# A change to a kernel

A Trainium2 kernel in raw Bass. Each change is traced through the code before it is run; then its result is given, and at the end why.

## The inputs

The reference program's inputs, by name, type and shape:

~~~text
x: float32 [50000, 256]
src: int32 [25000]
dst: int32 [25000]
edge_attr_256: float32 [25000, 256]
edge_attr_64: float32 [25000, 64]
L0_gnn_W1: float32 [256, 256]
L0_gnn_b1: float32 [256]
L0_gnn_gamma: float32 [256]
L0_gnn_beta: float32 [256]
L0_gnn_W2: float32 [256, 256]
L0_gnn_b2: float32 [256]
L0_gnn_eps: float32 [1]
L1_gnn_u: float32 [64, 128]
L1_gnn_W1: float32 [448, 512]
L1_gnn_b1: float32 [512]
L1_gnn_W2: float32 [512, 256]
L1_gnn_b2: float32 [256]
L2_gnn_W: float32 [256, 256]
L2_gnn_attn_l: float32 [8, 32]
L2_gnn_attn_r: float32 [8, 32]
L3_gnn_W: float32 [256, 256]
L3_gnn_att_src: float32 [4, 64]
L3_gnn_att_dst: float32 [4, 64]
L3_gnn_bias: float32 [256]
~~~

## The kernel

This version passes the check below. Parts that the changes do not touch are left out, as marked.

~~~python
import concourse.bass as bass
from concourse import mybir
from contextlib import ExitStack
class Step:
    def __init__(self, s, b, n):
        self.s, self.b, self.n = s, b, n
    def plus(self, d):
        t = self.b + d
        return Step(self.s + d, t % 2, self.n + t // 2)
    def known(self):
        return isinstance(self.s, int)
def run_steps(eng, total, body, start=0, peel=2):
    first, last = (start + peel + 1) // 2, (start + total - 2) // 2
    for s in range(start, 2 * first):
        body(Step(s, s % 2, s // 2))
    with eng.Fori(first, last) as n:
        body(Step(2 * n, 0, n))
        body(Step(2 * n + 1, 1, n))
    for s in range(2 * last, start + total):
        body(Step(s, s % 2, s // 2))
def at(s):
    return Step(s, s % 2, s // 2)
class Beat:
    def __init__(self, s, i, m, period):
        self.s, self.i, self.m, self.period = s, i, m, period
    def plus(self, d):
        t = self.i + d
        return Beat(self.s + d, t % self.period, self.m + t // self.period, self.period)
    def known(self):
        return isinstance(self.s, int)
# ... lines 31 to 36 left out
def run_beats(eng, total, body, period, peel=4, tail=4, start=0):
    first, last = -(-(start + peel) // period), (start + total - tail) // period
    for s in range(start, period * first):
        body(beat(s, period))
    with eng.Fori(first, last) as m:
        for i in range(period):
            body(Beat(period * m + i, i, m, period))
    for s in range(period * last, start + total):
        body(beat(s, period))
def wait(eng, sem, value):
    if not isinstance(value, int) or value > 0:
        eng.wait_ge(sem, value)
def gnn_program(nc, x, src, dst, ea256, ea64,
                w1_0, b1_0, gamma_0, beta_0, w2_0, b2_0, eps_0,
                u_1, w1_1, b1_1, w2_1, b2_1,
# ... lines 52 to 56 left out
    P = 128
    N, D = x.shape
    E, DE = ea64.shape
    HID = w1_1.shape[1]
    H2, H3 = al_2.shape[0], as_3.shape[0]
    FH = D // P
    KH = HID // P
    J = 4
    STEP = P * J
# ... lines 66 to 68 left out
    NS = -(-N // STEP)
    NLAST = (N - (NS - 1) * STEP) // J
    ES = -(-E // STEP)
    ELAST = (E - (ES - 1) * STEP) // J
    assert (NS - 1) * STEP + NLAST * J == N and (ES - 1) * STEP + ELAST * J == E
# ... lines 74 to 79 left out
    TW0 = D + DE + 4
    AW = 16
    TW = D + AW
    SC, MC = D, D + AW // 2
    tab0 = nc.dram_tensor("tab0", [TROWS, TW0], F32).ap()
    tab = nc.dram_tensor("tab", [N, TW], F32).ap()
    h1_d = nc.dram_tensor("h1_d", [NS, P, FH, STEP], F32).ap()
    x2_d = nc.dram_tensor("x2_d", [N, D], F32).ap()
    x3_d = nc.dram_tensor("x3_d", [N, D], F32).ap()
    def node_view(t, k, cols=slice(None), start=0):
        if k.known() and k.s - start == NS - 1:
            a = t[(NS - 1) * STEP:N, cols].rearrange("(p j) d -> p j d", j=J)
            return a, NLAST
        a = t[0:(NS - 1) * STEP, cols].rearrange("(s p j) d -> s p j d", p=P, j=J)
        return a[k.s - start, :, :, :], P
    def live(k, total):
        return not (k.known() and k.s >= total)
    ctx = ExitStack()
    with ctx:
        def sb(name, shape, dt=F32):
            return ctx.enter_context(nc.sbuf_tensor(name, shape, dt))
        def sem(name):
            return ctx.enter_context(nc.semaphore(name))
        ident = sb("ident", [P, P])
        early = sb("early", [P, J * P])
        lower = early[:, (J - 1) * P:J * P]
        trash4 = sb("trash4", [P, J])
        trash = trash4[:, 0:1]
        zero = sb("zero", [P, 3 * TW0])
        blank = sb("blank", [P, J, TW])
# ... lines 110 to 116 stand in the diff
        Wn = sb("Wn", [P, FH, D + H3])
        colv = sb("colv", [P, 3, FH])
        b1col = sb("b1col", [P, KH])
        u0 = sb("u0", [P, 1])
        hbias = sb("hbias", [P, KH])
        b2a = sb("b2a", [P, D])
        b2b = sb("b2b", [P, D])
        bias3 = sb("bias3", [P, D])
        att = {2: sb("att2", [P, 2, D]), 3: sb("att3", [P, 2, D])}
        onepe = sb("onepe", [P, 1])
        expo = sb("expo", [P, J])
        lneps = sb("lneps", [P, J])
        hold = sb("hold", [P, 3])
        bnA = sb("bnA", [P, FH])
        bnB = sb("bnB", [P, FH])
        IDX = sb("IDX", [P, 3, C], I32)
        NEG = sb("NEG", [P, C])
        CT = sb("CT", [P, P])
        fixg = sb("fixg", [P, 1], I32)
        fixs = sb("fixs", [P, 1], I32)
        ARENA = 32 * 1024
        arena = sb("arena", [P, ARENA])
        cursor = [0]
        def take(shape, dt=F32, parts=P):
            n = 1
            for d in shape:
                n *= d
            n += n % 2
            a = arena[0:parts, cursor[0]:cursor[0] + n]
            cursor[0] += n
            assert cursor[0] <= ARENA, cursor[0]
            if dt != F32:
                a = a.bitcast(dt)
            if len(shape) > 1:
                names = "abcd"[:len(shape)]
                pat = " ".join(names)
                m = 1
                for d in shape:
                    m *= d
                a = a[:, 0:m].rearrange(f"p ({pat}) -> p {pat}", **{c: d for c, d in zip(names, shape)})
            return a
        def fresh():
            cursor[0] = 0
        psum = ctx.enter_context(nc.psum_tensor("psum", [P, 8, 512], F32))
        s_phase = sem("s_phase")
        s_c = {k: sem(f"s_c_{k}") for k in ("id", "w", "wg3", "blank", "misc", "prep", "fill0")}
        s_hold = [sem(f"s_hold{i}") for i in range(2)]
# ... lines 164 to 167 left out
        def barrier(eng, k):
            eng.drain().then_inc(s_phase, 1)
            eng.wait_ge(s_phase, 5 * k)
# ... lines 171 to 173 left out
        NX, NC = 4, 8
# ... lines 175 to 193 left out
        edge1 = {k: sem(f"e1_{k}") for k in
                 ("idx", "pad", "ones", "srcF", "srow", "same", "cnt", "far", "d", "sidx", "msg",
                  "csum", "comb", "scat", "prep", "row", "wt")}
        e1_ea = [sem(f"e1_ea{b}") for b in range(NX)]
        e1_xg = [sem(f"e1_xg{b}") for b in range(NX)]
        q = edge1
        PADROW = N + J * P
        NFILL = TROWS // (3 * P)
        def p1_sync(sp):
            sp.wait_ge(q["pad"], 2)
            for I, a in ((srcI, src), (dstI, dst)):
                sp.dma_start(I[:, 0:ES - 1, :], a[0:(ES - 1) * STEP].rearrange("(s p j) -> p s j", p=P, j=J)).then_inc(q["idx"], 16)
                sp.dma_start(I[0:ELAST, ES - 1, :], a[(ES - 1) * STEP:E].rearrange("(p j) -> p j", j=J)).then_inc(q["idx"], 16)
            sp.wait_ge(s_c["id"], 1)
            t0 = tab0.rearrange("(k p r) c -> k p (r c)", p=P, r=3)
            with sp.Fori(0, NFILL) as i:
                sp.dma_start(t0[i, :, :], zero[:, :]).then_inc(s_c["fill0"], 16)
        def p1_act_loads(act):
# ... lines 212 to 218 stand in the diff
                     (lda, w_3.rearrange("(f p) d -> p f d", p=P)),
                     (b2a[:, :], b2_0.rearrange("(a d) -> a d", a=1).to_broadcast([P, D])),
                     (b2b[:, :], b2_1.rearrange("(a d) -> a d", a=1).to_broadcast([P, D])),
                     (bias3[:, :], bias_3.rearrange("(a d) -> a d", a=1).to_broadcast([P, D])),
                     (onepe[:, :], eps_0.rearrange("(a d) -> a d", a=1).to_broadcast([P, 1])),
                     (u0[:, :], u_1[0, :].rearrange("(p a) -> p a", a=1))]
            for i, v in enumerate((b1_0, gamma_0, beta_0)):
                for f in range(FH):
                    loads.append((colv[:, i, f:f + 1], v[f * P:(f + 1) * P].rearrange("(p a) -> p a", a=1)))
            for k in range(KH):
                loads.append((b1col[:, k:k + 1], b1_1[k * P:(k + 1) * P].rearrange("(p a) -> p a", a=1)))
            for L, vs in ((2, (al_2, ar_2)), (3, (as_3, ad_3))):
                for i, v in enumerate(vs):
                    loads.append((att[L][:, i, :], v.rearrange("h d -> (h d)").rearrange("(a n) -> a n", a=1).to_broadcast([P, D])))
# ... lines 233 to 244 left out
        ea_v = ea256[0:(ES - 1) * STEP, :].rearrange("(s p j) d -> s p j d", p=P, j=J)
        ef_v = ea64[0:(ES - 1) * STEP, :].rearrange("(s p j) d -> s p j d", p=P, j=J)
        def p1_scalar(act):
            def load(k):
                b = k.slot(NX)
                wait(act, q["csum"], J * (k.s - NX + 1))
                if k.known() and k.s == ES - 1:
                    act.dma_start(eat[0:ELAST, b, :, :], ea256[(ES - 1) * STEP:E, :].rearrange("(p j) d -> p j d", j=J)).then_inc(e1_ea[b], 16)
                    act.dma_start(msg[0:ELAST, b, :, D:D + DE], ea64[(ES - 1) * STEP:E, :].rearrange("(p j) d -> p j d", j=J)).then_inc(e1_ea[b], 16)
                else:
                    act.dma_start(eat[:, b, :, :], ea_v[k.s, :, :, :]).then_inc(e1_ea[b], 16)
                    act.dma_start(msg[:, b, :, D:D + DE], ef_v[k.s, :, :, :]).then_inc(e1_ea[b], 16)
# ... lines 257 to 260 left out
            def body(k):
                if live(k.plus(NX - 1), ES):
                    load(k.plus(NX - 1))
                for j in range(J):
# ... lines 265 to 267 left out
                    act.activation(comb[:, k.slot(NC), j, :], psum[:, 2 + j, 0:TW0], ACT.Copy).then_inc(q["comb"], 1)
            run_beats(act, ES, body, NC, peel=NC)
            for f in range(FH):
                act.wait_ge(q["wt"], f + 1)
                act.activation(Wg[3][:, f, 0:D], psum[:, 4 + f, 0:D], ACT.Copy).then_inc(s_c["wg3"], 1)
            act.wait_ge(q["wt"], FH + KH)
            for k in range(KH):
                act.activation(hbias[:, k:k + 1], psum[:, 6, k:k + 1], ACT.Identity, bias=b1col[:, k:k + 1]).then_inc(s_c["misc"], 1)
# ... lines 276 to 278 left out
        def p1_gpsimd(pool):
# ... lines 280 to 289 left out
            pool.memset(ident[:, :], 0.0).then_inc(s_c["id"], 1)
            pool.memset(early[:, :], 1.0).then_inc(s_c["id"], 1)
            pool.wait_ge(s_c["id"], 3)
            pool.affine_select(out=ident[:, :], in_=ident[:, :], compare_op=ALU.not_equal, fill=1.0, base=0,
# ... lines 294 to 322 left out
        def p1_vector(v):
# ... lines 324 to 327 left out
            def first(k):
                wait(v, q["srow"], k.s - 1)
                wait(v, q["same"], J * (k.s - 1))
                v.tensor_scalar(srcF[:, k.slot(2), :], srcI[:, k.s, :], 0.0, None, ALU.add).then_inc(q["srcF"], 1)
            first(beat(0, NC))
            def body(k):
                b = k.slot(2)
                if live(k.plus(1), ES):
                    first(k.plus(1))
# ... lines 337 to 343 left out
                for j in range(J):
                    v.wait_ge(q["same"], J * k.s + j + 1)
                    v.tensor_tensor_reduce(out=junk[j], in0=same[:, b, j, 0:(j + 1) * P], in1=early[:, (J - 1 - j) * P:J * P], scale=1.0, scalar=0.0,
                                           op0=ALU.mult, op1=ALU.add, accum_out=cnt[:, j:j + 1]).then_inc(q["cnt"], 1)
                v.wait_ge(q["cnt"], J * (k.s + 1))
                v.wait_ge(q["far"], k.s + 1)
                v.scalar_tensor_tensor(out=fsd, in0=cnt, scalar=0.5, in1=far, op0=ALU.is_lt, op1=ALU.mult).then_inc(q["d"], 1)
# ... lines 351 to 355 left out
                v.tensor_tensor(out=msg[:, k.slot(NX), :, 0:D], in0=xg[:, k.slot(NX), :, :], in1=eat[:, k.slot(NX), :, :], op=ALU.mult).then_inc(q["msg"], 1)
# ... lines 357 to 395 left out
        def p1_tensor(pe):
            pe.wait_ge(s_c["id"], 8)
            def rows(k):
# ... lines 399 to 401 left out
                for j in range(J):
                    last = pe.matmul(psum[:, b, j * P:(j + 1) * P], srcF[:, b, j:j + 1].to_broadcast([P, P]), ident[:, :],
                                     start=True, stop=True)
                last.then_inc(q["srow"], 1)
            rows(beat(0, NC))
            def body(k):
# ... lines 408 to 410 left out
                for j in range(J):
                    wait(pe, q["comb"], J * (k.s - 1) + j + 1)
                    for i in range(j, J):
                        last = pe.matmul(psum[:, 2 + j, 0:TW0], same[:, k.slot(2), i, j * P:(j + 1) * P], msg[:, k.slot(NX), i, :],
                                         start=(i == j), stop=(i == J - 1))
                    last.then_inc(q["csum"], 1)
# ... lines 417 to 419 left out
            for f in range(FH):
                for g in range(FH):
                    last = pe.transpose(psum[:, 4 + f, g * P:(g + 1) * P], lda[:, g, f * P:(f + 1) * P], ident[:, :])
                last.then_inc(q["wt"], 1)
# ... lines 424 to 426 left out
            pe.matmul(psum[:, 7, 0:P], dF[:, C - 1:C].to_broadcast([P, P]), ident[:, :], start=True, stop=True).then_inc(q["row"], 1)
# ... lines 428 to 436 left out
        p2 = {k: sem(f"p2_{k}") for k in ("h", "tr", "hT", "mm", "h1", "st", "fin", "sq")}
        NB = 4
        n_x = [sem(f"rows_in{b}") for b in range(NB)]
        n_t = [sem(f"table_in{b}") for b in range(NB)]
        n_w = [sem(f"rows_out{b}") for b in range(NB)]
        USES = [(NS + NB - 1 - b) // NB for b in range(NB)]
        def p2_sync(sp):
            r = p2
            def store(k):
                sp.wait_ge(r["h1"], FH * (k.s + 1))
                sp.dma_start(h1_d[k.s, :, :, :], h1[:, k.slot(4), :, :]).then_inc(n_w[k.slot(4)], 16)
            def body(k):
# ... lines 449 to 454 left out
                if not (k.known() and k.s < 5):
                    store(k.plus(-5))
            run_beats(sp, NS, body, 4, peel=8)
            for s in range(NS - 5, NS):
                store(beat(s, 4))
            for b in range(4):
                sp.wait_ge(n_w[b], 16 * ((NS + 3 - b) // 4))
        def p2_vector(v):
            r = p2
            def h(k):
# ... lines 465 to 467 left out
                wait(v, r["tr"], k.s - 1)
                v.scalar_tensor_tensor(out=p2h[:, k.slot(2), :, :], in0=p2x[:, b, :, :], scalar=onepe[:, 0:1], in1=p2a[:, b, :, :],
                                       op0=ALU.mult, op1=ALU.add).then_inc(r["h"], 1)
            h(beat(0, 4))
            h(beat(1, 4))
            def body(k):
                if live(k.plus(2), NS):
                    h(k.plus(2))
                for g in range(FH):
                    v.wait_ge(r["h1"], FH * k.s + g + 1)
                    a = h1[:, k.slot(4), g, :]
                    if k.known() and k.s == NS - 1:
# ... lines 480 to 489 left out
            v.tensor_tensor(out=bnA[:, :], in0=tA[:, :, 0], in1=colv[:, 1, :], op=ALU.mult).then_inc(r["fin"], 1)
            v.wait_ge(r["fin"], FH + 2)
            v.tensor_tensor(out=bnB[:, :], in0=mvb[:, :, 0], in1=bnA[:, :], op=ALU.mult).then_inc(r["fin"], 1)
# ... lines 493 to 497 left out
        def p2_scalar(act):
            r = p2
            def evac(k):
                b = k.slot(2)
                act.wait_ge(r["tr"], k.s + 1)
                wait(act, r["mm"], FH * (k.s - 1))
                for f in range(FH):
                    act.activation(hT[:, b, f, :], psum[:, 2 * b + f, :], ACT.Copy).then_inc(r["hT"], 1)
            evac(beat(0, 4))
            def body(k):
                if live(k.plus(1), NS):
                    evac(k.plus(1))
                wait(act, n_w[k.slot(4)], 16 * k.turn(4))
                wait(act, r["st"], FH * (k.s - 3))
                for g in range(FH):
                    act.wait_ge(r["mm"], FH * k.s + g + 1)
                    act.activation(h1[:, k.slot(4), g, :], psum[:, 4 + 2 * k.slot(2) + g, :], ACT.Identity, bias=colv[:, 0, g:g + 1]).then_inc(r["h1"], 1)
            run_beats(act, NS, body, 4)
        def p2_tensor(pe):
            r = p2
            def tr(k):
                b = k.slot(2)
                pe.wait_ge(r["h"], k.s + 1)
                wait(pe, r["hT"], FH * (k.s - 1))
                for f in range(FH):
                    for j in range(J):
                        last = pe.transpose(psum[:, 2 * b + f, j * P:(j + 1) * P], p2h[:, b, j, f * P:(f + 1) * P], ident[:, :])
                last.then_inc(r["tr"], 1)
            tr(beat(0, 4))
            def body(k):
                b = k.slot(2)
                if live(k.plus(1), NS):
                    tr(k.plus(1))
                pe.wait_ge(r["hT"], FH * (k.s + 1))
                wait(pe, r["h1"], FH * (k.s - 1))
                for g in range(FH):
                    for f in range(FH):
                        last = pe.matmul(psum[:, 4 + 2 * b + g, :], W1a[:, f, g * P:(g + 1) * P], hT[:, b, f, :],
                                         start=(f == 0), stop=(f == FH - 1))
                    last.then_inc(r["mm"], 1)
            run_beats(pe, NS, body, 4)
        def linker(eng, sm, k, per_step):
            c = [0]
            def link(ins):
# ... lines 542 to 544 left out
                eng.wait_ge(sm, k.s * per_step + c[0])
            return link
        class Norm:
# ... lines 548 to 562 left out
            def rstd(self, pool, k):
                pool.wait_ge(self.s["mv"], J * (k.s + 1))
                pool.tensor_tensor(out=self.ve, in0=self.mv[:, :, 1], in1=lneps[:, :], op=ALU.add).then_inc(self.s["ve"], 1)
                wait(pool, self.s["y"], J * k.s)
                pool.wait_ge(self.s["ve"], k.s + 1)
                pool.tensor_tensor(out=self.rs, in0=self.ve, in1=expo[:, :], op=ALU.pow).then_inc(self.s["rs"], 1)
            def scale(self, v, k, r, y):
                v.wait_ge(self.s["rs"], k.s + 1)
                for j in range(J):
                    v.tensor_scalar(y[:, j, :], r[:, j, :], self.mv[:, j, 0:1], self.rs[:, j:j + 1],
                                    ALU.subtract, ALU.mult).then_inc(self.s["y"], 1)
        fresh()
        p3h = take([2, FH, STEP])
# ... lines 576 to 600 stand in the diff
            return psum[:, BB + j // 2, (j % 2) * D:(j % 2 + 1) * D]
        def p3_sync(sp):
            sp.wait_ge(s_c["blank"], 2)
            def store(k):
                sp.wait_ge(lnB.s["y"], J * (k.s + 1))
                a, n = node_view(x2_d, k)
                sp.dma_start(a, x2[0:n, k.b, :, :]).then_inc(p3_w[k.b], 16)
            def body(k):
                wait(sp, p3["y"], FH * (k.s - 1))
                sp.dma_start(p3h[:, k.b, :, :], h1_d[k.s, :, :, :]).then_inc(p3_h[k.b], 16)
                wait(sp, p3["rA"], 2 * (k.s - 1))
                a, n = node_view(x, k)
                sp.dma_start(p3x[0:n, k.b, :, :], a).then_inc(p3_x[k.b], 16)
                wait(sp, p3["em"], k.s - 1)
                a, n = node_view(tab0, k, slice(D, TW0))
# ... lines 616 to 625 stand in the diff
            sp.wait_ge(p3_fill, 16 * NS)
        def p3_gpsimd(pool):
            def xb(k):
                pool.wait_ge(p3_x[k.b], 16 * (k.n + 1))
                pool.tensor_tensor(out=p3x[:, k.b, :, :], in0=p3x[:, k.b, :, :],
                                   in1=b2a[:, :].rearrange("p (a d) -> p a d", a=1).to_broadcast([P, J, D]), op=ALU.add).then_inc(p3["xb"], 1)
            def x1_b(k):
                pool.wait_ge(lnA.s["y"], J * (k.s + 1))
# ... lines 634 to 651 stand in the diff
                wait(act, p3["mmA"], J * k.s)
# ... lines 653 to 680 stand in the diff
                v.tensor_scalar(rc, p3e[:, k.b, :, DE], 1.0, None, ALU.max).then_inc(p3["mx"], 1)
# ... lines 682 to 690 stand in the diff
                    v.tensor_tensor(out=rA[:, 2 * i:2 * i + 2, :], in0=psum[:, BA + i, :].rearrange("p (j d) -> p j d", j=2),
                                    in1=p3x[:, k.b, 2 * i:2 * i + 2, :], op=ALU.add).then_inc(p3["rA"], 1)
# ... lines 693 to 699 stand in the diff
                wait(v, p3_w[k.b], 16 * k.n)
                for i in range(2):
                    v.wait_ge(p3["mmB"], J * k.s + 2 * i + 2)
                    v.tensor_tensor(out=x1b[:, k.b, 2 * i:2 * i + 2, :], in0=psum[:, BB + i, :].rearrange("p (j d) -> p j d", j=2),
                                    in1=x1b[:, k.b, 2 * i:2 * i + 2, :], op=ALU.add).then_inc(p3["rB"], 1)
# ... lines 705 to 714 stand in the diff
            def mmA(k):
                pe.wait_ge(p3["y"], FH * (k.s + 1))
                wait(pe, p3["rA"], 2 * k.s)
                for j in range(J):
# ... lines 719 to 763 stand in the diff
        once = {k: sem(f"g_{k}") for k in ("zero", "end", "old", "mb", "zb", "mx", "mt", "z2", "wx", "f0", "tw", "wT", "car", "new", "fr", "fix")}
        edge2 = {k: sem(f"g_{k}") for k in
                 ("tr", "ev", "mm", "eL", "e", "q", "M", "d", "w", "sA", "s", "A", "B", "S")}
        NG = 4
        gs = [sem(f"g_g{b}") for b in range(NG)]
        sc = [sem(f"g_s{b}") for b in range(NG)]
        def edge_pass(L, xtab, H):
            fresh()
            HD = D // H
            xs = take([NG, J, D])
            xd = take([NG, J, D])
            xT = take([2, 4, P])
            row = take([NG, J, TW])
# ... lines 777 to 788 left out
            mx = take([H])
# ... lines 790 to 792 left out
            T = L - 1
# ... lines 794 to 799 left out
            def g_gpsimd(pool):
                pool.memset(row, 0.0).then_inc(r["zero"], 1)
                def gather(s):
                    wait(pool, r["tr"], J * (s - NG + 1))
# ... lines 804 to 824 left out
                pool.wait_ge(r["fr"], 3 * T)
                pool.wait_ge(r["new"], 3 * T)
                pool.indirect_dma_start(out=tab[:, :], out_offset=bass.IndirectOffsetOnAxis(ap=fixs[:, 0:1], axis=0),
                                        in_=newrow[:, :], in_offset=None, bounds_check=N - 1, oob_is_err=False).then_inc(r["fix"], 16)
                pool.wait_ge(r["fix"], 16 * T)
            def g_tensor(pe):
                def tr(k, j):
                    if j == 0:
                        pe.wait_ge(gs[k.slot(4)], 16 * 2 * J * (k.turn(4) + 1))
                    wait(pe, r["ev"], J * k.s + j - 1)
                    for i, a in enumerate((xs, xd)):
                        for f in range(FH):
                            last = pe.transpose(psum[:, j % 2, (2 * i + f) * P:(2 * i + f + 1) * P], a[:, k.slot(4), j, f * P:(f + 1) * P], ident[:, :])
                    last.then_inc(r["tr"], 1)
                def mm(k, j):
# ... lines 840 to 845 left out
                    for f in range(FH):
                        last = pe.matmul(o[:, D:D + H], xT[:, j % 2, 2 + f, :], Wg[L][:, f, D + H:D + 2 * H], start=False, stop=(f == FH - 1))
                    last.then_inc(r["mm"], 1)
                tr(beat(S0, 4), 0)
                def body(k):
                    for j in range(J):
                        if j + 1 < J:
                            tr(k, j + 1)
                        elif live(k.plus(1), S1):
                            tr(k.plus(1), 0)
                        mm(k, j)
                run_beats(pe, CS, body, 4, start=S0)
                pe.wait_ge(r["end"], T)
                for h in range(H):
                    last = pe.matmul(psum[:, h // 4, (h % 4) * P:(h % 4 + 1) * P], endrow[:, MC + h:MC + h + 1].to_broadcast([P, P]), ident[:, :],
                                     start=True, stop=True)
                last.then_inc(r["mb"], 1)
                pe.wait_ge(r["wx"], T)
                for h in range(H):
                    last = pe.transpose(psum[:, F0 + h // 4, (h % 4) * P:(h % 4 + 1) * P], zb[:, h, :], ident[:, :])
                last.then_inc(r["tw"], 1)
                pe.wait_ge(r["wT"], T)
                for h in range(H):
                    pe.matmul(psum[:, F0 + 2, h * HD:(h + 1) * HD], wT[:, h, :], endrow[:, h * HD:(h + 1) * HD], start=True, stop=True)
                for h in range(H):
                    last = pe.matmul(psum[:, F0 + 3, h:h + 1], wT[:, h, :], endrow[:, SC + h:SC + h + 1], start=True, stop=True)
                last.then_inc(r["car"], 1)
            def g_scalar(act):
                def ev(k, j):
                    act.wait_ge(r["tr"], J * k.s + j + 1)
                    wait(act, r["mm"], J * k.s + j - 1)
                    act.activation(xT[:, j % 2, :, :], psum[:, j % 2, :].rearrange("p (i n) -> p i n", n=P), ACT.Copy).then_inc(r["ev"], 1)
# ... lines 878 to 882 left out
                def body(k):
                    for j in range(1, J):
                        ev(k, j)
                    if live(k.plus(1), S1):
# ... lines 887 to 889 left out
                act.wait_ge(r["z2"], 2 * T)
                act.activation(zb, zb, ACT.Exp).then_inc(r["wx"], 1)
                act.activation(f0, mx, ACT.Exp).then_inc(r["f0"], 1)
                act.wait_ge(r["tw"], T)
                act.activation(wT, psum[:, F0:F0 + H // 4, :].rearrange("p a (h n) -> p (a h) n", n=P), ACT.Copy).then_inc(r["wT"], 1)
            def heads(a):
                return a.rearrange("p (h a) -> p h a", a=1).to_broadcast([P, H, HD])
            def g_vector(v):
                v.wait_ge(r["zero"], T)
                def body(k):
# ... lines 900 to 903 left out
                    v.tensor_scalar(eL, scores, SLOPE, None, ALU.mult).then_inc(r["eL"], 1)
# ... lines 905 to 918 left out
                    for j in range(J):
                        wait(v, r["s"], J * k.s + j)
                        v.tensor_tensor(out=tS[:, j, :], in0=prev(j, SC, SC + H), in1=ww[:, b, 0, j, :], op=ALU.mult).then_inc(r["sA"], 1)
                        v.wait_ge(r["sA"], J * k.s + j + 1)
                        v.tensor_tensor(out=row[:, c, j, SC:SC + H], in0=tS[:, j, :], in1=ww[:, b, 1, j, :], op=ALU.add).then_inc(r["s"], 1)
                    for j in range(J):
                        wait(v, r["S"], J * k.s + j)
                        v.tensor_tensor(out=row[:, c, j, 0:D].rearrange("p (h c) -> p h c", h=H),
                                        in0=prev(j, 0, D).rearrange("p (h c) -> p h c", h=H), in1=heads(ww[:, b, 0, j, :]), op=ALU.mult).then_inc(r["A"], 1)
                        v.tensor_tensor(out=tB[:, j % 2, :].rearrange("p (h c) -> p h c", h=H),
                                        in0=psum[:, F0 + j, 0:D].rearrange("p (h c) -> p h c", h=H), in1=heads(ww[:, b, 1, j, :]), op=ALU.mult).then_inc(r["B"], 1)
                        v.wait_ge(r["A"], J * k.s + j + 1)
                        v.wait_ge(r["B"], J * k.s + j + 1)
                        v.tensor_tensor(out=row[:, c, j, 0:D], in0=row[:, c, j, 0:D], in1=tB[:, j % 2, :], op=ALU.add).then_inc(r["S"], 1)
# ... lines 933 to 936 left out
                v.wait_ge(r["mb"], T)
                v.tensor_tensor(out=zb, in0=psum[:, 0:H // 4, :].rearrange("p a (h n) -> p (a h) n", n=P),
                                in1=CT[:, :].rearrange("p (a n) -> p a n", a=1).to_broadcast([P, H, P]), op=ALU.add).then_inc(r["zb"], 1)
                v.wait_ge(r["zb"], T)
                v.tensor_reduce(mx, zb, AXX, ALU.max).then_inc(r["mx"], 1)
                v.wait_ge(r["mx"], T)
                v.wait_ge(r["old"], 16 * T)
                v.tensor_tensor(out=mt, in0=mx, in1=oldrow[:, MC:MC + H], op=ALU.max).then_inc(r["mt"], 1)
                v.wait_ge(r["mt"], T)
                v.tensor_tensor(out=zb, in0=zb, in1=mt.rearrange("p (h a) -> p h a", a=1).to_broadcast([P, H, P]), op=ALU.subtract).then_inc(r["z2"], 1)
                v.tensor_tensor(out=mx, in0=oldrow[:, MC:MC + H], in1=mt, op=ALU.subtract).then_inc(r["z2"], 1)
                v.wait_ge(r["f0"], T)
                v.tensor_copy(newrow, endrow).then_inc(r["fr"], 1)
                v.wait_ge(r["fr"], 3 * T - 2)
                v.tensor_copy(newrow[:, MC:MC + H], mt).then_inc(r["new"], 1)
                v.tensor_tensor(out=newrow[:, 0:D].rearrange("p (h c) -> p h c", h=H),
                                in0=oldrow[:, 0:D].rearrange("p (h c) -> p h c", h=H), in1=heads(f0), op=ALU.mult).then_inc(r["new"], 1)
                v.tensor_tensor(out=newrow[:, SC:SC + H], in0=oldrow[:, SC:SC + H], in1=f0, op=ALU.mult).then_inc(r["new"], 1)
                v.wait_ge(r["new"], 3 * T)
                v.wait_ge(r["car"], T)
# ... lines 957 to 959 left out
        nodes = {k: sem(f"n_{k}") for k in ("small", "o", "mn", "ex", "elu", "r", "st", "mv", "ve", "rs", "nm", "y")}
        nodes3 = {k: sem(f"n3_{k}") for k in ("tr", "xT", "mm", "small", "d", "w", "cc", "oS", "ob", "oh")}
        def node_pass(L, xin, xout, H):
# ... lines 963 to 990 left out
            def slot_wait(eng, sems, k, extra):
                b = k.slot(NB)
                wait(eng, sems[b], 16 * (k.turn(NB) + Z4[b] + extra))
            def n_sync(sp):
                def store(k):
                    b = k.slot(NB)
                    sp.wait_ge(r["y"], J * (k.s + Z + 1))
                    a, n = node_view(xout, k)
                    sp.dma_start(a, y[0:n, b, :, :]).then_inc(n_w[b], 16)
# ... lines 1000 to 1014 left out
            def n_tensor(pe):
                def tr(k):
                    slot_wait(pe, n_x, k, 1)
                    wait(pe, r["xT"], FH * k.s)
                    for f in range(FH):
                        for j in range(J):
                            last = pe.transpose(psum[:, f, j * P:(j + 1) * P], xt[:, k.slot(NB), j, f * P:(f + 1) * P], ident[:, :])
                    last.then_inc(r["tr"], 1)
                def mm(k):
                    pe.wait_ge(r["xT"], FH * (k.s + 1))
                    wait(pe, r["oh"], k.s)
                    for j in range(J):
                        for f in range(FH):
                            last = pe.matmul(psum[:, 2 + j, 0:D + H], xT[:, f, j * P:(j + 1) * P], Wn[:, f, :], start=(f == 0), stop=(f == FH - 1))
                        last.then_inc(r["mm"], 1)
# ... lines 1030 to 1033 left out
            def relu_exp(act, k):
# ... lines 1035 to 1037 left out
                act.activation(ex[:, b, :, :], o[:, k.slot(NB), :, :], ACT.Relu, scale=-1.0).then_inc(r["mn"], 1)
                act.wait_ge(r["mn"], k.s + Z + 1)
                act.activation(ex[:, b, :, :], ex[:, b, :, :], ACT.Exp, scale=-1.0).then_inc(r["ex"], 1)
            def normed(act, k):
# ... lines 1042 to 1044 left out
                for j in range(J):
                    act.activation(y[:, k.slot(NB), j, :], rr[:, b, j, :], ACT.Identity, bias=nm[:, b, j:j + 1], scale=rsd[:, b, j:j + 1]).then_inc(r["y"], 1)
            def n_scalar(act):
                def evac(k):
                    act.wait_ge(r["tr"], k.s + 1)
                    wait(act, r["mm"], J * k.s)
                    for f in range(FH):
                        act.activation(xT[:, f, :], psum[:, f, :], ACT.Copy).then_inc(r["xT"], 1)
# ... lines 1053 to 1074 left out
            def rstd(pool, k):
                b = k.slot(2)
                pool.wait_ge(r["mv"], J * (k.s + Z + 1))
                pool.tensor_tensor(out=ve, in0=mv[:, b, :, 1], in1=lneps[:, :], op=ALU.add).then_inc(r["ve"], 1)
                wait(pool, r["y"], J * (k.s + Z - 1))
                pool.wait_ge(r["ve"], k.s + Z + 1)
                pool.tensor_tensor(out=rsd[:, b, :], in0=ve, in1=expo[:, :], op=ALU.pow).then_inc(r["rs"], 1)
            def n_gpsimd(pool):
                def weighted2(k):
                    pool.wait_ge(r["small"], 2 * (k.s + 1))
                    wait(pool, r["elu"], k.s - NB + 1)
                    pool.tensor_tensor(out=o[:, k.slot(NB), :, :].rearrange("p j (h c) -> p j h c", h=H), in0=tt[:, k.slot(NB), :, 0:D].rearrange("p j (h c) -> p j h c", h=H),
                                       in1=rs[:, k.slot(2), :, :].rearrange("p j (h a) -> p j h a", a=1).to_broadcast([P, J, H, HD]), op=ALU.mult).then_inc(r["o"], 1)
                def weighted3(k):
                    pool.wait_ge(r["cc"], k.s + 1)
                    wait(pool, r["o"], k.s + Z)
                    pool.tensor_tensor(out=oS.rearrange("p j (h c) -> p j h c", h=H), in0=tt[:, k.slot(NB), :, 0:D].rearrange("p j (h c) -> p j h c", h=H),
                                       in1=cc[:, k.slot(2), 0, :, :].rearrange("p j (h a) -> p j h a", a=1).to_broadcast([P, J, H, HD]), op=ALU.mult).then_inc(r["oS"], 1)
                    pool.wait_ge(r["oS"], k.s + 1)
                    pool.tensor_tensor(out=oS, in0=oS, in1=bias3[:, :].rearrange("p (a d) -> p a d", a=1).to_broadcast([P, J, D]), op=ALU.add).then_inc(r["ob"], 1)
# ... lines 1095 to 1105 left out
            def n_vector(v):
# ... lines 1107 to 1113 left out
                def factors3(k):
# ... lines 1115 to 1122 left out
                    v.scalar_tensor_tensor(out=es, in0=loops, scalar=SLOPE, in1=l1, op0=ALU.mult, op1=ALU.max).then_inc(r["small"], 1)
# ... lines 1124 to 1129 left out
                def shares3(k):
# ... lines 1131 to 1134 left out
                    v.tensor_tensor(out=t1, in0=s, in1=ww[:, 0, :, :], op=ALU.mult).then_inc(r["small"], 1)
# ... lines 1136 to 1141 left out
                    v.tensor_tensor(out=cc[:, b, :, :, :].rearrange("p i j h -> p i (j h)"), in0=ww.rearrange("p i j h -> p i (j h)"),
                                    in1=den.rearrange("p (a j) h -> p a (j h)", a=1).to_broadcast([P, 2, J * H]), op=ALU.mult).then_inc(r["cc"], 1)
                    v.wait_ge(r["cc"], k.s + 1)
                    wait(v, r["elu"], k.s + Z - NB + 1)
                    v.tensor_tensor(out=o[:, k.slot(NB), :, :].rearrange("p j (h c) -> p j h c", h=H), in0=psum[:, 2:2 + J, 0:D].rearrange("p j (h c) -> p j h c", h=H),
                                    in1=cc[:, b, 1, :, :].rearrange("p j (h a) -> p j h a", a=1).to_broadcast([P, J, H, HD]), op=ALU.mult).then_inc(r["oh"], 1)
                def shift(k):
                    b = k.slot(2)
                    v.wait_ge(r["rs"], k.s + Z + 1)
                    v.scalar_tensor_tensor(out=nm[:, b, :], in0=mv[:, b, :, 0], scalar=-1.0, in1=rsd[:, b, :], op0=ALU.mult, op1=ALU.mult).then_inc(r["nm"], 1)
# ... lines 1152 to 1233 left out
~~~

## The check

Each version is built for the chip and then run in the instruction-level simulator with its race detector on. The run must end, and the outputs must be finite and agree with the reference within bounds. A version can fail by a data race, a semaphore race, a deadlock, NaN or inf, wrong values, a read of memory that it has not written, or a refusal by the build. The simulator fills memory that was never written with NaN and refuses most reads of bytes that still belong to an earlier tile.

## Change 1, to the kernel above

~~~diff
--- before.py
+++ after.py
@@ -110,7 +110,7 @@
         W1a = sb("W1a", [P, FH, D])
         W2a = sb("W2a", [P, FH, D])
         W1b = sb("W1b", [P, FH, HID])
-        W1e = sb("W1e", [DE, HID])
+        W1e = sb("W1e", [P, HID])
         W1u = sb("W1u", [P, HID])
         W2b = sb("W2b", [P, KH, D])
         Wg = {2: sb("Wg2", [P, FH, D + 2 * H2]), 3: sb("Wg3", [P, FH, D + 2 * H3])}
@@ -212,7 +212,8 @@
             loads = [(W1a[:, :, :], w1_0.rearrange("(f p) d -> p f d", p=P)),
                      (W2a[:, :, :], w2_0.rearrange("(f p) d -> p f d", p=P)),
                      (W1b[:, :, :], w1_1[0:D, :].rearrange("(f p) d -> p f d", p=P)),
-                     (W1e[:, :], w1_1[D:D + DE, :]),
+                     (W1e[0:DE, :], w1_1[D:D + DE, :]),
+                     (W1e[DE:P, :], w1_1[D:D + DE, :]),
                      (W1u[:, :], w1_1[D + DE:D + DE + P, :]),
                      (W2b[:, :, :], w2_1.rearrange("(f p) d -> p f d", p=P)),
                      (Wg[2][:, :, 0:D], w_2.rearrange("(f p) d -> p f d", p=P)),
@@ -576,25 +577,26 @@
         p3y = take([FH, STEP])
         p3x = take([2, J, D])
         p3e = take([2, J, DE + 4])
-        em = take([J, DE])
+        em = take([J, 2, DE])
         rc = take([J])
         rA = take([J, D])
         x1 = take([2, J, D])
         x1b = take([2, J, D])
         x1T = take([FH, STEP])
-        eT = take([STEP], parts=DE)
+        eT = take([STEP])
         hid = take([KH, STEP])
         x2 = take([2, J, D])
         lnA = Norm({k: sem(f"lnA_{k}") for k in ("st", "mv", "ve", "rs", "y")})
         lnB = Norm({k: sem(f"lnB_{k}") for k in ("st", "mv", "ve", "rs", "y")})
-        p3 = {k: sem(f"p3_{k}") for k in ("y", "xb", "mmA", "rA", "mx", "rc", "em", "ringw", "ringr", "trx", "x1T",
+        p3 = {k: sem(f"p3_{k}") for k in ("y", "xb", "mmA", "rA", "mx", "rc", "em", "tr", "T", "hidw", "hidr",
                                           "x1b", "mmB", "rB")}
         p3_h = [sem(f"p3_h{b}") for b in range(2)]
         p3_x = [sem(f"p3_x{b}") for b in range(2)]
         p3_e = [sem(f"p3_e{b}") for b in range(2)]
         p3_w = [sem(f"p3_w{b}") for b in range(2)]
         p3_fill = sem("p3_fill")
-        BA, BT, BR, BB = 0, 2, 4, 6
+        BA, BT, BR, BB = 0, 2, 3, 6
+        RING = 3
         def outA(j):
             return psum[:, BA + j // 2, (j % 2) * D:(j % 2 + 1) * D]
         def outB(j):
@@ -616,10 +618,10 @@
                 sp.dma_start(p3e[0:n, k.b, :, :], a).then_inc(p3_e[k.b], 16)
                 a, n = node_view(tab, k)
                 sp.dma_start(a, blank[0:n, :, :]).then_inc(p3_fill, 16)
-                if not (k.known() and k.s < 3):
-                    store(k.plus(-3))
+                if not (k.known() and k.s < 4):
+                    store(k.plus(-4))
             run_steps(sp, NS, body, peel=4)
-            for s in (NS - 3, NS - 2, NS - 1):
+            for s in range(NS - 4, NS):
                 store(Step(s, s % 2, s // 2))
             for b in range(2):
                 sp.wait_ge(p3_w[b], 16 * ((NS + 1 - b) // 2))
@@ -634,18 +636,20 @@
                 wait(pool, p3["rB"], 2 * (k.s - 1))
                 pool.tensor_tensor(out=x1b[:, k.b, :, :], in0=x1[:, k.b, :, :],
                                    in1=b2b[:, :].rearrange("p (a d) -> p a d", a=1).to_broadcast([P, J, D]), op=ALU.add).then_inc(p3["x1b"], 1)
-            k0 = Step(0, 0, 0)
-            xb(k0)
-            lnA.rstd(pool, k0)
-            x1_b(k0)
+            for s in range(2):
+                xb(at(s))
+                lnA.rstd(pool, at(s))
+                x1_b(at(s))
+            xb(at(2))
             def body(k):
-                nxt = k.plus(1)
-                if live(nxt, NS):
-                    xb(nxt)
-                    lnA.rstd(pool, nxt)
-                    x1_b(nxt)
+                if live(k.plus(2), NS):
+                    lnA.rstd(pool, k.plus(2))
                 lnB.rstd(pool, k)
-            run_steps(pool, NS, body)
+                if live(k.plus(3), NS):
+                    xb(k.plus(3))
+                if live(k.plus(2), NS):
+                    x1_b(k.plus(2))
+            run_steps(pool, NS, body, peel=2)
         def p3_scalar(act):
             def y(k):
                 act.wait_ge(p3_h[k.b], 16 * (k.n + 1))
@@ -653,28 +657,27 @@
                 for f in range(FH):
                     act.activation(p3y[:, f, :], p3h[:, k.b, f, :], ACT.Relu, bias=bnB[:, f:f + 1], scale=bnA[:, f:f + 1]).then_inc(p3["y"], 1)
             def evac(k):
-                act.wait_ge(p3["ringw"], 5 * k.s + 1)
-                wait(act, p3["mmB"], J * (k.s - 1))
-                act.activation(eT, psum[0:DE, BR + k.b, :], ACT.Copy).then_inc(p3["ringr"], 1)
-                act.wait_ge(p3["trx"], k.s + 1)
                 for f in range(FH):
-                    act.activation(x1T[:, f, :], psum[:, BT + f, :], ACT.Copy).then_inc(p3["x1T"], 1)
+                    act.wait_ge(p3["tr"], (FH + 1) * k.s + f + 1)
+                    act.activation(x1T[:, f, :], psum[:, BT, :], ACT.Copy).then_inc(p3["T"], 1)
+                act.wait_ge(p3["tr"], (FH + 1) * (k.s + 1))
+                act.activation(eT, psum[:, BT, :], ACT.Copy).then_inc(p3["T"], 1)
             def relu(k):
                 wait(act, p3["mmB"], J * k.s)
                 for c in range(KH):
-                    act.wait_ge(p3["ringw"], 5 * k.s + 2 + c)
-                    act.activation(hid[:, c, :], psum[:, BR + (k.b + 1 + c) % 2, :], ACT.Relu, bias=hbias[:, c:c + 1]).then_inc(p3["ringr"], 1)
-            k0 = Step(0, 0, 0)
-            y(k0)
-            evac(k0)
-            y(k0.plus(1))
+                    act.wait_ge(p3["hidw"], KH * k.s + c + 1)
+                    act.activation(hid[:, c, :], psum[:, BR + c % RING, :], ACT.Relu, bias=hbias[:, c:c + 1]).then_inc(p3["hidr"], 1)
+            y(at(0))
+            y(at(1))
+            evac(at(0))
+            y(at(2))
             def body(k):
                 relu(k)
                 if live(k.plus(1), NS):
                     evac(k.plus(1))
-                if live(k.plus(2), NS):
-                    y(k.plus(2))
-            run_steps(act, NS, body)
+                if live(k.plus(3), NS):
+                    y(k.plus(3))
+            run_steps(act, NS, body, peel=2)
         def p3_vector(v):
             def first(k):
                 v.wait_ge(p3_e[k.b], 16 * (k.n + 1))
@@ -682,9 +685,9 @@
                 v.wait_ge(p3["mx"], k.s + 1)
                 v.reciprocal(rc, rc).then_inc(p3["rc"], 1)
                 v.wait_ge(p3["rc"], k.s + 1)
-                wait(v, p3["ringw"], 5 * (k.s - 1) + 1)
-                v.tensor_tensor(out=em, in0=p3e[:, k.b, :, 0:DE],
-                                in1=rc.rearrange("p (j a) -> p j a", a=1).to_broadcast([P, J, DE]), op=ALU.mult).then_inc(p3["em"], 1)
+                wait(v, p3["tr"], (FH + 1) * k.s)
+                v.tensor_tensor(out=em, in0=p3e[:, k.b, :, 0:DE].rearrange("p j (a d) -> p j a d", a=1).to_broadcast([P, J, 2, DE]),
+                                in1=rc.rearrange("p (j a d) -> p j a d", a=1, d=1).to_broadcast([P, J, 2, DE]), op=ALU.mult).then_inc(p3["em"], 1)
                 v.wait_ge(p3["xb"], k.s + 1)
                 for i in range(2):
                     v.wait_ge(p3["mmA"], J * k.s + 2 * i + 2)
@@ -693,7 +696,7 @@
                 v.wait_ge(p3["rA"], 2 * (k.s + 1))
                 lnA.stats(v, k, rA)
                 wait(v, p3["x1b"], k.s - 1)
-                wait(v, p3["trx"], k.s - 1)
+                wait(v, p3["tr"], (FH + 1) * (k.s - 1))
                 lnA.scale(v, k, rA, x1[:, k.b, :, :])
             def second(k):
                 v.wait_ge(p3["x1b"], k.s + 1)
@@ -705,10 +708,11 @@
                 v.wait_ge(p3["rB"], 2 * (k.s + 1))
                 lnB.stats(v, k, x1b[:, k.b, :, :])
                 lnB.scale(v, k, x1b[:, k.b, :, :], x2[:, k.b, :, :])
-            first(Step(0, 0, 0))
+            first(at(0))
+            first(at(1))
             def body(k):
-                if live(k.plus(1), NS):
-                    first(k.plus(1))
+                if live(k.plus(2), NS):
+                    first(k.plus(2))
                 second(k)
             run_steps(v, NS, body)
         def p3_tensor(pe):
@@ -719,45 +723,64 @@
                     for f in range(FH):
                         last = pe.matmul(outA(j), p3y[:, f, j * P:(j + 1) * P], W2a[:, f, :], start=(f == 0), stop=(f == FH - 1))
                     last.then_inc(p3["mmA"], 1)
-            def tr(k):
+            def tr_x(k, f):
+                wait(pe, p3["T"], (FH + 1) * k.s + f)
+                pe.wait_ge(lnA.s["y"], J * (k.s + 1))
+                for j in range(J):
+                    last = pe.transpose(psum[:, BT, j * P:(j + 1) * P], x1[:, k.b, j, f * P:(f + 1) * P], ident[:, :])
+                last.then_inc(p3["tr"], 1)
+            def tr_e(k):
+                pe.wait_ge(p3["T"], (FH + 1) * k.s + FH)
                 pe.wait_ge(p3["em"], k.s + 1)
-                wait(pe, p3["x1T"], FH * k.s)
-                wait(pe, p3["ringr"], 5 * k.s - 1)
-                pe.wait_ge(lnA.s["y"], J * (k.s + 1))
+                for j in range(J):
+                    last = pe.transpose(psum[:, BT, j * P:(j + 1) * P], em[:, j, :, :].rearrange("p a d -> p (a d)"), ident[:, :])
+                last.then_inc(p3["tr"], 1)
+            def edges(c):
+                h = (c % 2) * DE
+                pe.matmul(psum[:, BR + c % RING, :], W1e[h:h + DE, c * P:(c + 1) * P], eT[h:h + DE, :], start=True, stop=False)
+            def nodes(c):
                 for f in range(FH):
-                    for j in range(J):
-                        last = pe.transpose(psum[:, BT + f, j * P:(j + 1) * P], x1[:, k.b, j, f * P:(f + 1) * P], ident[:, :])
-                last.then_inc(p3["trx"], 1)
-                for j in range(J):
-                    last = pe.transpose(psum[0:DE, BR + k.b, j * P:(j + 1) * P], em[:, j, :], ident[:, :])
-                last.then_inc(p3["ringw"], 1)
+                    last = pe.matmul(psum[:, BR + c % RING, :], W1b[:, f, c * P:(c + 1) * P], x1T[:, f, :], start=False, stop=(f == FH - 1))
+                last.then_inc(p3["hidw"], 1)
             def hidden(k):
-                pe.wait_ge(p3["x1T"], FH * (k.s + 1))
+                pe.wait_ge(p3["T"], (FH + 1) * (k.s + 1))
+                wait(pe, p3["hidr"], KH * k.s)
+                edges(0)
+                edges(1)
+                nodes(0)
+                nodes(1)
+                pe.wait_ge(p3["hidr"], KH * k.s + 1)
+                edges(2)
+                edges(3)
+                nodes(2)
+                nodes(3)
+            def mmB(k, j):
+                wait(pe, p3["rB"], 2 * k.s)
                 for c in range(KH):
-                    pe.wait_ge(p3["ringr"], 5 * k.s + max(c, 1))
-                    o = psum[:, BR + (k.b + 1 + c) % 2, :]
-                    pe.matmul(o, W1b[:, 0, c * P:(c + 1) * P], x1T[:, 0, :], start=True, stop=False)
-                    pe.matmul(o, W1b[:, 1, c * P:(c + 1) * P], x1T[:, 1, :], start=False, stop=False)
-                    pe.matmul(o, W1e[:, c * P:(c + 1) * P], eT, start=False, stop=True).then_inc(p3["ringw"], 1)
-            def mmB(k):
-                wait(pe, p3["rB"], 2 * k.s)
-                pe.wait_ge(p3["ringr"], 5 * (k.s + 1))
-                for j in range(J):
-                    for c in range(KH):
-                        last = pe.matmul(outB(j), hid[:, c, j * P:(j + 1) * P], W2b[:, c, :], start=(c == 0), stop=(c == KH - 1))
-                    last.then_inc(p3["mmB"], 1)
-            k0 = Step(0, 0, 0)
-            mmA(k0)
-            tr(k0)
+                    if c == KH - 1:
+                        pe.wait_ge(p3["hidr"], KH * (k.s + 1))
+                    elif c == 0:
+                        pe.wait_ge(p3["hidr"], KH * (k.s + 1) - 1)
+                    last = pe.matmul(outB(j), hid[:, c, j * P:(j + 1) * P], W2b[:, c, :], start=(c == 0), stop=(c == KH - 1))
+                last.then_inc(p3["mmB"], 1)
+            mmA(at(0))
+            mmA(at(1))
+            for f in range(FH):
+                tr_x(at(0), f)
+            tr_e(at(0))
             def body(k):
                 nxt = k.plus(1)
-                if live(nxt, NS):
-                    mmA(nxt)
                 hidden(k)
-                if live(nxt, NS):
-                    tr(nxt)
-                mmB(k)
-            run_steps(pe, NS, body)
+                if live(k.plus(2), NS):
+                    mmA(k.plus(2))
+                for j in range(J):
+                    if live(nxt, NS):
+                        if j < FH:
+                            tr_x(nxt, j)
+                        elif j == FH:
+                            tr_e(nxt)
+                    mmB(k, j)
+            run_steps(pe, NS, body, peel=2)
         PHASES.append((p1_sync, p1_scalar, p1_gpsimd, p1_vector, p1_tensor))
         PHASES.append((p2_sync, p2_scalar, p2_gpsimd, p2_vector, p2_tensor))
         PHASES.append((p3_sync, p3_scalar, p3_gpsimd, p3_vector, p3_tensor))
~~~

### Trace

1. Hunks in order.
- W1e grows from DE to P partitions. A second load writes `W1e[DE:P, :]`.
- Arena: `em` becomes [J, 2, DE] and `eT` takes all partitions. The semaphores `ringw/ringr/trx/x1T` give way to `tr/T/hidw/hidr`. Banks: BA 0-1, BT 2, BR 3-5 with RING = 3, BB 6-7.
- Sync: the store lag goes from 3 to 4, with a four-store tail.
- Pool: two prologue steps, then the order lnA.rstd(k+2), lnB.rstd(k), xb(k+3), x1_b(k+2).
- Scalar: `evac` counts FH+1 copies per step through one bank. `relu` uses the ring, and `y` runs three ahead.
- Vector: `em` is written twice wide, its waits move to `tr`, and `first` runs two ahead of `second`.
- Tensor: transposes are split and placed between the `mmB` groups. `edges` uses half rows, and `mmA` runs two ahead.

2. W1e. Both halves receive `w1_1[D:D + DE, :]`, so `W1e[h:h + DE]` is written for h = 0 and h = 64, taking DE = 64 (the name ea64, and FH+1 = 3 transposes of 128 columns). The count waited on for the loads stands in lines left out, so nothing is concluded there. In `edges`, stationary and moving operands both start at partition h and the output starts at partition 0, which is legal. `em` as "p (a d)" gives 128 contiguous columns, so eT holds the edge features in partitions 0-63 and again in 64-127. The arithmetic closes.

3. Hidden ring. The old count of five per step was 1 + KH, so KH = 4. Chunks use banks 3, 4, 5, 3. At step k the PE waits hidr >= 4k, so every chunk of k-1 has been read. edges(3) rewrites bank 3 after `pe.wait_ge(p3["hidr"], KH * k.s + 1)`, the read of chunk 0. Could edges(0) and edges(1), on different row groups, meet in one bank? They target banks 3 and 4, and edges(2) and edges(3) target 5 and 3. Each group opens with start=True in its own bank, so no open group is cleared.

4. Bank 2. tr_x(k,0) waits T >= 3k, tr_x(k,1) waits 3k+1, tr_e waits 3k+2. evac waits tr >= 3k+1, 3k+2, 3k+3. Strict alternation holds. Does evac(k+1) overwrite x1T while hidden(k) reads it? tr_x(k+1,0) is issued after hidden(k), and the Trainium skill's TensorE page states that matmuls complete in program order. So the tr increment covers those reads, and likewise for eT.

5. mmB. hid chunks 0-2 need hidr >= 4k+3 and chunk 3 needs 4k+4; both waits are present. relu(k+1) rewrites hid after mmB >= 4(k+1). Banks 6-7 are guarded by `wait(pe, p3["rB"], 2 * k.s)`. Each half-bank group is finished before the next begins.

6. Start-up and progress. PE: mmA(0), mmA(1) (y >= 4, rA >= 2), then tr_x(0,0). Scalar: y(0), y(1) (mmA >= 4), evac(0), y(2) (mmA >= 8). Vector: first(0), then first(1), whose em waits tr >= 3. tr_e(0) supplies that without needing first(1). Body 0: hidden(0) needs T >= 3; mmA(2) needs y >= 6 and rA >= 4, both supplied by earlier work. In a middle trip, first(k+2) needs tr >= 3(k+2). That comes from tr_e(k+1), after mmB(k,0) and mmB(k,1), which need only rB of k-1. No cycle.

7. Sync. peel=4 unrolls s = 0..3, so the loop begins at s = 4 and store(0) is right. The tail stores NS-4..NS-1. second(k) waits p3_w[k.b] >= 16n, meaning store(k-2), which sync issues in body k+2. The loads before it need y(k), rA(k) and em(k), all from first(k) or earlier. Again no cycle.

8. x1 buffers. first(k) rewrites x1[k.b] after `wait(v, p3["x1b"], k.s - 1)` and tr >= 3(k-1), which cover both readers of step k-2. em is rewritten after tr >= 3k, covering tr_e(k-1).

9. x1b has two slots. Its writers are x1_b on Pool and the rB add on Vector. Its readers are `lnB.stats` and `lnB.scale(v, k, x1b[:, k.b, :, :], ...)`, the latter last. What holds x1_b(k+2) back from slot k.b until scale(k) has read it? Its waits are lnA.y >= J*(k+3) and rB >= 2(k+1). rB of step k comes before stats and scale of step k.
Before the change Vector ran second(k) in body(k) and first(k+2) in body(k+1), so lnA.y of k+2 came after the lnB.scale of k. Now body(k) runs `first(k.plus(2))` and then `second(k)`, so lnA.y of k+2 comes before it.

10. Real numbers, k = 0.
- Vector: first(0), first(1), first(2) takes lnA.y to 12, then second(0): rB to 2, lnB.stats, wait lnB.rs >= 1, four scales reading x1b[:, 0].
- Pool body(0): lnA.rstd(2), then lnB.rstd(0), which waits lnB.mv >= 4 and raises rs to 1. Next xb(3), then x1_b(2), with lnA.y >= 12 and rB >= 2.
- Both counts of x1_b(2) are already met when rs reaches 1. x1_b(2) writes all of x1b[:, 0] while the scales of step 0 read it.

11. Does another wait on Pool's path close it? lnB.rstd(0) waits lnB.y at 0, so none. For general k it waits J*k, the scales of k-1 only. lnA.rstd(k+2) concerns lnA. xb(3) waits the load of x step 3, which sync issues after rA >= 4, y >= 4 and em >= 2, before second(0); the sync bodies 0-2 before it hold no store, and body 3 issues that load before any store (k.s < 4). For a later k, the load for xb(k+3) follows stores only up to k-2. None waits lnB.y of step k. The stats read is closed through mv; the scale read is not. The pair also differs in engine, so program order does not help. The same pair recurs at k = 1 with slot 1 and in each loop trip.

12. Weighing. The waits over PSUM, hid, x1T and em hold, and no deadlock was found. x1_b(k+2) writing x1b against lnB.scale(k) reading it has no ordering edge on any schedule, so the race detector should report it in the third phase's first body. Overwritten values could also make results wrong, but the unordered pair is met first. The forecast is a data race on x1b in SBUF.

Verdict before the run: it fails with a data race (chance of passing: 4 in 100).

### Result

The version failed with a data race.

~~~text
RaceCondition: Single-core race (core 0)
READ(arena) without proper synchronization with prior op WRITE(arena) which is Pool instruction #429, but this READ is only synchronized with Pool instructions through #427.
Prior Instruction I-4381 :  PL TensorTensor wait:S[p3_rB]>=2 out=[dt.float32@arena_set+9252:[[32768, 128], [1, 1024]]] in=[dt.float32@arena_set+7204:[[32768, 128], [1, 1024]], dt.float32@b2b_set:[[256, 128], [0, 4], [1, 256]]] op=AluOpType.add  update:S[p3_x1b]++1
Current Instruction I-9927 : DVE TensorScalarPtr wait:S[lnB_rs]>=1 out=[dt.float32@arena_set+14884:[[32768, 128], [1, 256]]] in=[dt.float32@arena_set+9252:[[32768, 128], [1, 256]], dt.float32@arena_set+16998:[[32768, 128], [1, 1]], dt.float32@arena_set+17010:[[32768, 128], [1, 1]]] op0=AluOpType.subtract reverse0=False op1=AluOpType.mult reverse1=False apply_transpose=False is_tensor_scalar_addr=False is_scalar_tensor_tensor=False is_tensor_tensor_scan=False negate_second_output=False  update:S[lnB_y]++1
~~~

## Trying a fix

Steps 9 and 10 found this fault: Pool instruction #429, waiting for p3_rB >= 2, is x1_b(2) writing arena offset 9252. The DVE read after lnB_rs >= 1 is lnB.scale(0). A repair has to hold x1_b(k) until the scales of k-2 finish; that wait belongs in x1_b, the only Pool writer.

~~~diff
--- before.py
+++ after.py
@@ -635,4 +635,5 @@
                 pool.wait_ge(lnA.s["y"], J * (k.s + 1))
                 wait(pool, p3["rB"], 2 * (k.s - 1))
+                wait(pool, lnB.s["y"], J * (k.s - 1))
                 pool.tensor_tensor(out=x1b[:, k.b, :, :], in0=x1[:, k.b, :, :],
                                    in1=b2b[:, :].rearrange("p (a d) -> p a d", a=1).to_broadcast([P, J, D]), op=ALU.add).then_inc(p3["x1b"], 1)
~~~

x1_b(k+2) now waits for lnB.y >= J*(k+1), which the last scale of step k supplies. The new risk is a cycle. Pool runs lnB.rstd(k) and xb(k+3) before this wait, and Vector's first(k+2) and second(k) need only x1b counts up to k+1, so none appears. Prologue calls give no positive count. No buffer is added. A second fault behind the first, perhaps in left-out lines, is the remaining risk. Chance of passing: 90 in 100.

The patched version deadlocked.

~~~text
DeadlockException: Deadlock detected!
simulate(): machine quiescent with 36 timeline(s) still parked — deadlock:
  core 0 I-10162: parked on SemWait { wait: SyncWait { sync_type: semaphore, id: 177, ant_name: Some("p3_mmB"), wait_mode: sem_ge_imm, wait_value: Some(386), wait_reg: None }, receive_overhead_ns: 7 }
  core 0 I-10164: parked on DeviceAcquire { device: Engine { engine: DVE, component: WAIT_STAGE }, role: OTHER, parts: DeviceParts { mask: 65535, mode: 0 } }
  core 0 I-10166: parked on DeviceAcquire { device: Engine { engine: DVE, component: WAIT_STAGE }, role: OTHER, parts: DeviceParts { mask: 65535, mode: 0 } }
  core 0 I-10167: parked on DeviceAcquire { device: Engine { engine: DVE, component: WAIT_STAGE }, role: OTHER, parts: DeviceParts { mask: 65535, mode: 0 } }
[cut]
~~~

### A second try, on top of the first

The race on x1b is gone; a deadlock that it hid now shows. Vector, the only printed waiter of this form, waits p3_mmB >= 386 = 4*96 + 2, which is second(96), i = 0. The rest of the message is cut. `live` answers True for a loop step, and run_steps leaves at least two steps after the loop. With an even NS, likely 98, the last loop step is 95, so `y(k.plus(3))` asks for step 98, whose load sync never issues. Scalar parks before relu(96), hidr stops, and mmB(96, 0) never comes. `xb(k.plus(3))` on Pool has the same slip. The change's lead of three set both off. A repair has to leave three known steps after those two loops; a tail argument keeps the lead and other callers.

~~~diff
--- before.py
+++ after.py
@@ -10,6 +10,6 @@
     def known(self):
         return isinstance(self.s, int)
-def run_steps(eng, total, body, start=0, peel=2):
-    first, last = (start + peel + 1) // 2, (start + total - 2) // 2
+def run_steps(eng, total, body, start=0, peel=2, tail=2):
+    first, last = (start + peel + 1) // 2, (start + total - tail) // 2
     for s in range(start, 2 * first):
         body(Step(s, s % 2, s // 2))
@@ -651,5 +651,5 @@
                 if live(k.plus(2), NS):
                     x1_b(k.plus(2))
-            run_steps(pool, NS, body, peel=2)
+            run_steps(pool, NS, body, peel=2, tail=3)
         def p3_scalar(act):
             def y(k):
@@ -679,5 +679,5 @@
                 if live(k.plus(3), NS):
                     y(k.plus(3))
-            run_steps(act, NS, body, peel=2)
+            run_steps(act, NS, body, peel=2, tail=3)
         def p3_vector(v):
             def first(k):
~~~

With tail=3 the last loop step is at most NS-4, so its step plus three is at most NS-1, and `live` stops the later calls in the unrolled steps. Vector and PE look two ahead and keep a tail of two, which suffices. Each step still runs once, in the same order. The risk is a left-out call or a later phase with another fault; the printed waits of the third phase show no further cycle. Chance of passing: 91 in 100.

The patched version passed the check.

The passing run confirms the added wait and the `tail=3` arguments together; no run tested the Pool and Scalar hunks apart, and the patched version was not run on a chip. The patch cures both faults. It gives up only the unsafe overlap of x1_b(k+2) with the scales of step k, and one loop trip becomes unrolled steps. The kept rB wait is now implied by the new one. That NS is 98 follows from x [50000, 256] and `NS = -(-N // STEP)` with STEP = 512.

## Why change 1 failed

The deciding rule, from the message and the code, is that a slot whose last reader runs on another engine may be rewritten only after a wait that covers that reader, for example directly or through the program order of its engine. In the passing kernel the lnA.y wait gave that cover through Vector's issue order.

The second rule is from the code: a loop body that calls a stage d steps ahead with a symbolic step needs at least d known steps after the loop, because `live` cannot stop the call.

The Trainium skill's overview says engines run in parallel and unsynchronised access to one memory is a real hazard, so a chip could read overwritten rows (not run).

The trace in hindsight. The forecast was right, by the true cause. Steps 9 to 11 decided it. The arena offset 9252 fits only DE = 64, settling step 2's inference.

Step 6 is false in "which need only rB of k-1": mmB(k,0) also waits hidr >= 4k+3, then 4k+4. Step 9 is false in "Its readers are `lnB.stats` and `lnB.scale`": the rB add reads x1b too, through `in1`. Step 11 lists em >= 2 with the counts before the x load of step 3; sync's own wait for it stands after that load, but rA >= 4 already implies it through Vector's program order. The conclusion about the race is unchanged.

Step 12's "no deadlock was found" never followed the last loop trip, and the first try showed the deadlock there once the race was gone. Step 6 had followed only the start and a middle trip. The patched version's `tail=3` removes it.

To carry over. When a change makes one stage of a software pipeline run further ahead, recheck every slot-reuse wait whose safety came from the old issue order: it must still cover the slot's last reader. Also run the last symbolic loop trip against the new lookahead.
